# Moving the second convolution's output add from the Vector engine to an accumulating DMA, with early stores of the residual

A Trainium2 kernel in raw Bass, reviewed for correctness before it was run.

## The reference

~~~python
import numpy as np
import jax
import jax.numpy as jnp
def _softmax(x, axis=-1):
    return jax.nn.softmax(x, axis=axis)
def _gelu(x):
    return jax.nn.gelu(x, approximate=True)
def _silu(x):
    return jax.nn.silu(x)
def _sigmoid(x):
    return jax.nn.sigmoid(x)
def _layernorm(x, axis=-1, eps=1e-05):
    m = jnp.mean(x, axis=axis, keepdims=True)
    v = jnp.var(x, axis=axis, keepdims=True)
    return (x - m) / jnp.sqrt(v + eps)
def _scatter_add(tgt, idx, src, axis=0):
    return tgt.at[idx].add(src)
def _segment_sum(src, seg, n):
    return jax.ops.segment_sum(src, seg, n)
kernel_name = 'mk_conv_preact_d2_conv_nchw256_r2_5adcac'
def setup_inputs(seed: int=0):
    np.random.seed(seed)
    _w = jnp.asarray
    def _rec_inputs():
        import jax
        import jax.numpy as jnp
        _gk = jax.random.key(seed)
        x = -0.0003929 + 0.9999 * jax.random.normal(jax.random.fold_in(_gk, 1), (16, 128, 32, 32), jnp.float32)
        return x
    x = _rec_inputs()
    def _L0_conv_setup():
        import jax, jax.numpy as jnp
        import numpy as np
        from jax import lax
        BN_EPS = 1e-05
        key = jax.random.key(seed)
        ks = jax.random.split(key, 4)
        B, C1, H, W = (16, 128, 32, 32)
        E, C2, K = (4, 128, 3)
        x = jax.random.normal(ks[0], (B, C1, H, W), dtype=jnp.float32)
        w_route = jax.random.normal(ks[1], (E, C1), dtype=jnp.float32) * 0.02
        b_route = jnp.zeros((E,), dtype=jnp.float32)
        w_experts = jax.random.normal(ks[2], (E, C2, C1, K, K), dtype=jnp.float32) * 0.02
        bn_gamma = jnp.ones((C2,), dtype=jnp.float32)
        bn_beta = jnp.zeros((C2,), dtype=jnp.float32)
        bn_mean = jnp.zeros((C2,), dtype=jnp.float32)
        bn_var = jnp.ones((C2,), dtype=jnp.float32)
        return {'x': x, 'w_route': w_route, 'b_route': b_route, 'w_experts': w_experts, 'bn_gamma': bn_gamma, 'bn_beta': bn_beta, 'bn_mean': bn_mean, 'bn_var': bn_var}
    _L0_conv_all = _L0_conv_setup()
    _L0_conv_in = {k: v for k, v in _L0_conv_all.items() if k in ('w_route', 'b_route', 'w_experts', 'bn_gamma', 'bn_beta', 'bn_mean', 'bn_var')}
    del _L0_conv_all
    def _L1_conv_setup():
        import jax, jax.numpy as jnp
        import numpy as np
        key = jax.random.key(seed)
        kx, kw = jax.random.split(key)
        x = jax.random.normal(kx, (32, 128, 56, 56), dtype=jnp.float32)
        W = jax.random.normal(kw, (128, 128, 3, 3), dtype=jnp.float32)
        return {'x': x, 'W': W}
    _L1_conv_all = _L1_conv_setup()
    _L1_conv_in = {k: v for k, v in _L1_conv_all.items() if k in ('W',)}
    del _L1_conv_all
    return {'x': x, 'L0_conv_w_route': _L0_conv_in['w_route'], 'L0_conv_b_route': _L0_conv_in['b_route'], 'L0_conv_w_experts': _L0_conv_in['w_experts'], 'L0_conv_bn_gamma': _L0_conv_in['bn_gamma'], 'L0_conv_bn_beta': _L0_conv_in['bn_beta'], 'L0_conv_bn_mean': _L0_conv_in['bn_mean'], 'L0_conv_bn_var': _L0_conv_in['bn_var'], 'L1_conv_W': _L1_conv_in['W']}
def reference(x, L0_conv_w_route, L0_conv_b_route, L0_conv_w_experts, L0_conv_bn_gamma, L0_conv_bn_beta, L0_conv_bn_mean, L0_conv_bn_var, L1_conv_W):
    import jax
    import jax.numpy as jnp
    def _L0_conv_ref(x, w_route, b_route, w_experts, bn_gamma, bn_beta, bn_mean, bn_var):
        import jax, jax.numpy as jnp
        import numpy as np
        from jax import lax
        BN_EPS = 1e-05
        pooled = jnp.mean(x, axis=(2, 3))
        routing = jax.nn.sigmoid(pooled @ w_route.T + b_route)
        E, Co, Ci, kh, kw = w_experts.shape
        w = w_experts.reshape(E * Co, Ci, kh, kw)
        pad = kh // 2
        y = lax.conv_general_dilated(x, w, window_strides=(1, 1), padding=[(pad, pad), (pad, pad)], dimension_numbers=('NCHW', 'OIHW', 'NCHW'))
        B, _, Ho, Wo = y.shape
        y = y.reshape(B, E, Co, Ho, Wo)
        out = jnp.einsum('beohw,be->bohw', y, routing)
        inv = bn_gamma / jnp.sqrt(bn_var + BN_EPS)
        out = out * inv[None, :, None, None] + (bn_beta - bn_mean * inv)[None, :, None, None]
        return jax.nn.silu(out)
    def _L1_conv_ref(x, W):
        import jax, jax.numpy as jnp
        import numpy as np
        Wb = jnp.sign(W)
        out = jax.lax.conv_general_dilated(x, Wb, window_strides=(1, 1), padding=((1, 1), (1, 1)), rhs_dilation=(1, 1), dimension_numbers=('NCHW', 'OIHW', 'NCHW'), feature_group_count=1)
        return out
    def _gn(v, G=32, eps=1e-05):
        B_, C_, H_, W_ = v.shape
        g = v.reshape(B_, G, C_ // G, H_, W_)
        m = jnp.mean(g, axis=(2, 3, 4), keepdims=True)
        s = jnp.var(g, axis=(2, 3, 4), keepdims=True)
        return ((g - m) / jnp.sqrt(s + eps)).reshape(v.shape)
    def _ln_c(v, eps=1e-06):
        m = jnp.mean(v, axis=1, keepdims=True)
        s = jnp.var(v, axis=1, keepdims=True)
        return (v - m) / jnp.sqrt(s + eps)
    def _ln_t(v, eps=1e-05):
        m = jnp.mean(v, axis=-1, keepdims=True)
        s = jnp.var(v, axis=-1, keepdims=True)
        return (v - m) / jnp.sqrt(s + eps)
    def _to_tokens(v):
        B_, C_, H_, W_ = v.shape
        return v.reshape(B_, C_, H_ * W_).transpose(0, 2, 1)
    def _from_tokens(t, like):
        B_, C_, H_, W_ = like.shape
        return t.transpose(0, 2, 1).reshape(B_, C_, H_, W_)
    x = x + _L0_conv_ref(_gn(x), L0_conv_w_route, L0_conv_b_route, L0_conv_w_experts, L0_conv_bn_gamma, L0_conv_bn_beta, L0_conv_bn_mean, L0_conv_bn_var)
    x = x + _L1_conv_ref(_gn(x), L1_conv_W)
    return x
_drawn_inputs = setup_inputs
def setup_inputs(seed=0):
    import zlib
    import numpy as np
    out = dict(_drawn_inputs(seed))
    spreads = {'L0_conv_b_route': (0.0, 0.381),
     'L0_conv_bn_gamma': (1.0, 0.2),
     'L0_conv_bn_beta': (0.0, 0.1),
     'L0_conv_bn_mean': (0.0, 0.1),
     'L0_conv_bn_var': (1.0, 0.2)}
    factors = {'L0_conv_w_route': 52.774}
    for name, (base, spread) in spreads.items():
        noise = np.random.default_rng([zlib.crc32(name.encode()), seed]).standard_normal(out[name].shape)
        drawn = base * np.exp(spread * noise) if base else spread * noise
        out[name] = jnp.asarray(drawn.astype(out[name].dtype))
    for name, factor in factors.items():
        out[name] = (out[name] * factor).astype(out[name].dtype)
    return out
~~~

## The kernel before

This version passed the check below.

~~~python
from contextlib import ExitStack
import numpy as np
import concourse.bass as bass
from concourse import mybir
F32 = mybir.dt.float32
F16 = mybir.dt.float16
ALU = mybir.AluOpType
ACT = mybir.ActivationFunctionType
AX_X = mybir.AxisListType.X
B, C, H, W = 16, 128, 32, 32
E, K = 4, 3
HW = H * W
GROUPS = 32
GSIZE = C // GROUPS
PH, PW = H + 2, W + 2
TILES = H // 2
NU = 4
KCO = K * C
BANK = 512
GN_EPS = 1e-5
BN_EPS = 1e-5
ACT_SCALE = 256.0
MORDER = (0, 2, 1, 3)
G0, G2, G1 = 0, 1, 2
SLOT = (0, 2, 3, 1)
EARLY = 2
LATE = 2
IN, MID = 0, 1
SQ = 32
SG = SQ // GSIZE
WARM = (9, 8)
P_GAMMA, P_BETA, P_MEAN, P_VAR, P_WROUTE, P_BROUTE, P_COLS = 0, 1, 2, 3, 4, 8, 12
def build(nc, x, w_experts, w_sign, params, out):
    x_v = x.rearrange("b c h w -> b c (h w)")
    out_v = out.rearrange("b c h w -> b c (h w)")
    we_v = w_experts.rearrange("p k e x o -> p k e (x o)")
    x_halves = x.rearrange("b c (s h) w -> b s c (h w)", s=2)
    ws_v = w_sign.rearrange("p y x o -> p (y x o)")
    with ExitStack() as ctx:
        def sb(name, shape, dt=F32):
            return ctx.enter_context(nc.sbuf_tensor(name, shape, dt))
        def psum(name, shape):
            return ctx.enter_context(nc.psum_tensor(name, shape, F32))
        def sem(name):
            return ctx.enter_context(nc.semaphore(name))
        X = sb("X", [C, B * HW])
        we = sb("we", [C, E, K, KCO])
        U = [sb(f"U{p}", [C, NU, KCO]) for p in range(2)]
        g02 = sb("g02", [C, KCO])
        scaled = sb("scaled", [C, E - 1, KCO])
        xn = sb("xn", [C, PH, PW])
        V = [sb(f"V{p}", [C, NU, TILES, PW]) for p in range(2)]
        m2s = sb("m2s", [C, BANK])
        m12 = sb("m12", [C, 2, BANK])
        y = sb("y", [C, H, W])
        hn = sb("hn", [C, HW])
        hi = [sb(f"hi{p}", [C, PH, PW], F16) for p in range(2)]
        lo = [sb(f"lo{p}", [C, PH, PW], F16) for p in range(2)]
        ws_raw = sb("ws_raw", [C, K * KCO])
        ws_pos = sb("ws_pos", [C, K * KCO], F16)
        ws_neg = sb("ws_neg", [C, K * KCO], F16)
        ws = sb("ws", [C, K * KCO], F16)
        prm = sb("prm", [C, P_COLS])
        ones = sb("ones", [C, C])
        nhalf = sb("nhalf", [C, 2])
        bn_ve = sb("bn_ve", [C, 1])
        bn_rs = sb("bn_rs", [C, 1])
        bn_scale = sb("bn_scale", [C, 1])
        bn_mscale = sb("bn_mscale", [C, 1])
        bn_shift = sb("bn_shift", [C, 1])
        stat = sb("stat", [C, 2 * SQ])
        halves = sb("halves", [C, 2, 6])
        nmean = sb("nmean", [C, 2])
        statT = sb("statT", [C, 2 * SQ])
        gsumT = sb("gsumT", [C, SG])
        dev2T = sb("dev2T", [C, SQ])
        spreadT = sb("spreadT", [C, SQ])
        gspreadT = sb("gspreadT", [C, SG])
        normT = sb("normT", [C, 3 * SQ])
        norm = sb("norm", [C, 3 * SQ])
        rstd = sb("rstd", [C, 2])
        gbias = sb("gbias", [C, 2])
        mean, var = stat[:, 0:2], stat[:, SQ:SQ + 2]
        ve, ngmean, dev_in = norm[:, 0:2], norm[:, SQ:SQ + 2], norm[:, 2 * SQ + IN:2 * SQ + IN + 1]
        contrib = sb("contrib", [C, E])
        pooled = sb("pooled", [C, E])
        bshare = sb("bshare", [C, E])
        wroute = sb("wroute", [C, E])
        junk = sb("junk", [C, HW])
        th = sb("th", [C, E])
        warm_out = sb("warm_out", [C, 1])
        hsum = sb("hsum", [C, 1])
        route = [sb(f"route{p}", [C, E]) for p in range(2)]
        pm = [psum(f"pm{k}", [C, BANK]) for k in range(NU)]
        pc = psum("pc", [C, 2, BANK])
        ps_route = psum("ps_route", [C, BANK])
        ps_warm = psum("ps_warm", [C, BANK])
        ps_logits = ps_route[:, 0:E]
        x_loaded = [sem("x_loaded0"), sem("x_loaded1")]
        x_half_loaded = sem("x_half_loaded")
        we_loaded = [sem(f"we_loaded{g}") for g in range(K)]
        ws_loaded = sem("ws_loaded")
        prm_loaded = sem("prm_loaded")
        stored = sem("stored")
        zeroed = sem("zeroed")
        bn_ve_ready = sem("bn_ve_ready")
        bn_rs_ready = sem("bn_rs_ready")
        bn_ready = sem("bn_ready")
        ws_ready = sem("ws_ready")
        mean_in_ready = sem("mean_in_ready")
        mean_mid_ready = sem("mean_mid_ready")
        nmean_in_ready = sem("nmean_in_ready")
        nmean_mid_ready = sem("nmean_mid_ready")
        var_in_ready = sem("var_in_ready")
        var_mid_ready = sem("var_mid_ready")
        statT_ready = sem("statT_ready")
        gsumT_ready = sem("gsumT_ready")
        dev2T_ready = sem("dev2T_ready")
        spreadT_ready = sem("spreadT_ready")
        gspreadT_ready = sem("gspreadT_ready")
        normT_ready = sem("normT_ready")
        norm_ready = sem("norm_ready")
        rstd_ready = sem("rstd_ready")
        gbias_ready = sem("gbias_ready")
        contrib_ready = sem("contrib_ready")
        pooled_ready = sem("pooled_ready")
        plogits_ready = sem("plogits_ready")
        route_prm_ready = sem("route_prm_ready")
        tanh_ready = sem("tanh_ready")
        route_ready = sem("route_ready")
        xn_ready = sem("xn_ready")
        scaled_ready = sem("scaled_ready")
        summed = sem("summed")
        v_pool_ready = sem("v_pool_ready")
        v_ready = sem("v_ready")
        mix_first = sem("mix_first")
        mixed = sem("mixed")
        kernel_ready = sem("kernel_ready")
        m_ready = sem("m_ready")
        m2_copied = sem("m2_copied")
        m12_ready = sem("m12_ready")
        y_ready = sem("y_ready")
        silu_ready = sem("silu_ready")
        h_ready = sem("h_ready")
        hn_ready = sem("hn_ready")
        hi_ready = sem("hi_ready")
        lo_ready = sem("lo_ready")
        conv_ready = sem("conv_ready")
        out_ready = sem("out_ready")
        def img(i):
            return X[:, bass.ts(i, HW)]
        def has(i):
            return not isinstance(i, int) or 0 <= i < B
        def wait(eng, s, n):
            if not isinstance(n, int) or n > 0:
                eng.wait_ge(s, n)
        def at(i, n):
            return isinstance(i, int) and i == n
        def apart(eng):
            eng.wait_ge(prm_loaded, 16)
        def chained(t):
            return has(t + 2) or has(t)
        def is_early(i):
            return isinstance(i, int) and i < EARLY
        def mixed_before(i):
            return (E - 1) * (2 * i if is_early(i) else i + EARLY)
        def out_parts(i):
            if i == B - 1:
                return ((BANK, BANK + BANK // 2), (0, BANK), (BANK + BANK // 2, HW))
            return ((0, BANK), (BANK, HW))
        def conv_psum(first, last):
            bank = first // BANK
            if last - first < BANK and last == HW:
                return pm[0][:, 0:last - first]
            return pc[:, bank, first - bank * BANK:last - bank * BANK]
        def sums_before(i):
            if isinstance(i, int) and i > B - LATE:
                return B - LATE + sum(len(out_parts(j)) for j in range(B - LATE, i))
            return i
        def transform_rows(k):
            return ((0, 2, ALU.subtract), (1, 2, ALU.add), (2, 1, ALU.subtract), (1, 3, ALU.subtract))[k]
        def pipeline(eng, step):
            lo_t, hi_t = 2, B - 2
            for t in range(-2, lo_t):
                step(t, t % 2)
            with eng.Fori(lo_t, hi_t - 1, 2) as t:
                step(t, 0)
                step(t + 1, 1)
            for t in range(hi_t, B + 2):
                step(t, t % 2)
        block = ctx.enter_context(nc.Block())
        @block.sync
        def _(sp):
            def load(i, p):
                sp.dma_start(img(i), x_v[i, :, :]).then_inc(x_loaded[p], 16)
            sp.dma_start(img(0)[:, 0:BANK], x_halves[0, 0, :, :]).then_inc(x_half_loaded, 16)
            sp.dma_start(img(0)[:, BANK:HW], x_halves[0, 1, :, :]).then_inc(x_loaded[0], 16)
            sp.dma_start(prm[:], params).then_inc(prm_loaded, 16)
            for slot, row in ((G0, 0), (G2, 2), (G1, 1)):
                sp.dma_start(we[:, :, slot, :], we_v[:, row, :, :]).then_inc(we_loaded[slot], 16)
            load(1, 1)
            sp.dma_start(ws_raw[:], ws_v).then_inc(ws_loaded, 16)
            with sp.Fori(2, B - 1, 2) as i:
                for p in range(2):
                    sp.wait_ge(x_loaded[p], i * 8)
                    load(i + p, p)
            with sp.Fori(0, B - LATE) as i:
                sp.wait_ge(out_ready, i + 1)
                sp.dma_start(out_v[i, :, :], img(i)).then_inc(stored, 16)
            for i in range(B - LATE, B):
                for n, (first, last) in enumerate(out_parts(i)):
                    sp.wait_ge(out_ready, sums_before(i) + n + 1)
                    sp.dma_start(out_v[i, :, first:last], img(i)[:, first:last]).then_inc(stored, 16)
            sp.wait_ge(stored, 16 * sums_before(B))
        @block.gpsimd
        def _(pool):
            nc.gpsimd.memset(nhalf[:], -0.5).then_inc(zeroed, 1)
            nc.gpsimd.memset(ones[:], 1.0).then_inc(zeroed, 1)
            for buf in (xn, *hi, *lo):
                nc.gpsimd.memset(buf[:, 0:PH:PH - 1, :], 0.0).then_inc(zeroed, 1)
                nc.gpsimd.memset(buf[:, 1:PH - 1, 0:PW:PW - 1], 0.0).then_inc(zeroed, 1)
            nc.gpsimd.memset(stat[:], 0.0).then_inc(zeroed, 1)
            for p in range(2):
                nc.gpsimd.memset(V[p][:].rearrange("p k t w -> p (k t) w")[:, :, 0:PW:PW - 1], 0.0).then_inc(zeroed, 1)
            pool.wait_ge(zeroed, 1)
            pool.wait_ge(bn_ve_ready, 1)
            nc.gpsimd.tensor_tensor(bn_rs[:], bn_ve[:], nhalf[:, 0:1], ALU.pow).then_inc(bn_rs_ready, 1)
            def first_transform(k):
                pool.wait_ge(xn_ready, 1)
                a, b, op = transform_rows(k)
                nc.gpsimd.tensor_tensor(V[0][:, k, :, 1:1 + W], xn[:, a:a + H - 1:2, 1:1 + W],
                                        xn[:, b:b + H - 1:2, 1:1 + W], op).then_inc(v_pool_ready, 1)
            def sum_g2(i):
                pool.wait_ge(mix_first, K + i if i > 0 else 2)
                for e in range(1, E):
                    pool.wait_ge(scaled_ready, (E - 1) * i + e)
                    if e > 1:
                        pool.wait_ge(summed, (E - 1) * i + e - 1)
                    nc.gpsimd.tensor_tensor(U[i][:, G2, :], U[i][:, G2, :], scaled[:, e - 1, :], ALU.add) \
                      .then_inc(summed, 1)
            def compare_weights(w, op):
                pool.wait_ge(ws_loaded, 16)
                nc.gpsimd.tensor_scalar(w[:], ws_raw[:], 0.0, None, op).then_inc(ws_ready, 1)
            def norm_power(t):
                if chained(t):
                    pool.wait_ge(norm_ready, t + 3)
                    nc.gpsimd.tensor_tensor(rstd[:], ve, nhalf[:], ALU.pow).then_inc(rstd_ready, 1)
            def first_low_part():
                pool.wait_ge(hn_ready, 1)
                pool.wait_ge(hi_ready, 1)
                nc.gpsimd.tensor_tensor(lo[0][:, 1:1 + H, 1:1 + W], hn[:].rearrange("p (h w) -> p h w", h=H),
                                        hi[0][:, 1:1 + H, 1:1 + W], ALU.subtract).then_inc(lo_ready, 1)
            def step(t, p):
                if at(t, 1):
                    first_low_part()
                if at(t, -1):
                    first_transform(2)
                    sum_g2(0)
                    first_transform(1)
                    first_transform(3)
                if at(t, 0):
                    compare_weights(ws_pos, ALU.is_gt)
                    sum_g2(1)
                    compare_weights(ws_neg, ALU.is_lt)
                    pool.wait_ge(ws_ready, 2)
                    nc.gpsimd.tensor_tensor(ws[:], ws_pos[:], ws_neg[:], ALU.subtract).then_inc(ws_ready, 1)
                norm_power(t)
            pipeline(pool, step)
        @block.tensor
        def _(pe):
            def warm(products):
                for n in range(products):
                    nc.tensor.matmul(ps_warm[:, 0:C], ones[:], ones[:], start=True, stop=True)
            def route_logits(i):
                if has(i):
                    pe.wait_ge(pooled_ready, i + 1)
                    nc.tensor.matmul(ps_logits, ones[:], pooled[:], start=True, stop=True) \
                      .then_inc(plogits_ready, 1)
            def condconv_row(t, p, n):
                if not has(t):
                    return
                k = MORDER[n]
                if at(t, 0):
                    if n == 0:
                        pe.wait_ge(v_ready, 1)
                    else:
                        pe.wait_ge(v_pool_ready, n)
                else:
                    pe.wait_ge(v_ready, NU * t + n + 1 - (NU - 1))
                if k == 0:
                    pe.wait_ge(mixed, mixed_before(t) + E - 1)
                elif k == 2:
                    pe.wait_ge(kernel_ready, 3 * t + 2)
                elif k == 1:
                    pe.wait_ge(kernel_ready, 3 * t + 3)
                if k == 2:
                    wait(pe, m2_copied, t)
                elif k == 1:
                    wait(pe, m12_ready, 2 * t)
                else:
                    wait(pe, y_ready, 2 * t - (1 if k == 0 else 0))
                for kx in range(K):
                    mm = nc.tensor.matmul(pm[k][:], U[p][:, SLOT[k], kx * C:(kx + 1) * C],
                                          V[p][:, k, :, kx:kx + W], start=(kx == 0), stop=(kx == K - 1))
                mm.then_inc(m_ready, 1)
            def product(p, part, tap, first, last):
                ky, kx = tap // K, tap % K
                mm = nc.tensor.matmul(conv_psum(first, last), ws[:, tap * C:(tap + 1) * C],
                                      (hi, lo)[part][p][:, first // W + ky:last // W + ky, kx:kx + W],
                                      start=(part == 0 and tap == 0), stop=(part == 1 and tap == K * K - 1))
                if part == 1 and tap == K * K - 1:
                    mm.then_inc(conv_ready, 1)
            def sign_conv(i, p):
                pe.wait_ge(hi_ready, i + 1)
                wait(pe, out_ready, i)
                for part in range(2):
                    if part == 1:
                        pe.wait_ge(lo_ready, i + 1)
                    for half in range(2):
                        for tap in range(K * K):
                            product(p, part, tap, half * BANK, (half + 1) * BANK)
            def sign_conv_last(p):
                one, two, three = out_parts(B - 1)
                for part, (first, last) in ((0, two), (0, one), (1, one), (1, two), (0, three), (1, three)):
                    if part == 0 and (first, last) == two:
                        pe.wait_ge(hi_ready, B)
                        pe.wait_ge(out_ready, sums_before(B - 1) - 1)
                    if part == 0 and (first, last) == one:
                        pe.wait_ge(hi_ready, B + 1)
                        pe.wait_ge(out_ready, sums_before(B - 1))
                    if part == 1 and (first, last) == one:
                        pe.wait_ge(lo_ready, B)
                    if part == 0 and (first, last) == three:
                        pe.wait_ge(y_ready, 2 * B)
                    for tap in range(K * K):
                        product(p, part, tap, first, last)
            def step(t, p):
                if at(t, -2) or at(t, -1):
                    if at(t, -1):
                        warm(WARM[0])
                    route_logits(t + 1)
                    if at(t, -1):
                        warm(WARM[1])
                    return
                for n in range(NU):
                    condconv_row(t, p, n)
                    if n == (2 if at(t, 0) else NU - 1 if at(t, 1) else 1):
                        route_logits(t + 1)
                if at(t, 1):
                    pe.wait_ge(ws_ready, 3)
                if at(t, B):
                    sign_conv_last(1 - p)
                elif has(t - 1):
                    sign_conv(t - 1, 1 - p)
            pe.wait_ge(zeroed, 2)
            pe.wait_ge(prm_loaded, 16)
            pipeline(pe, step)
        @block.scalar
        def _(act):
            def stats_in(i, p):
                if has(i):
                    apart(act)
                    act.wait_ge(x_loaded[p], 16 * (i // 2 + 1) if isinstance(i, int) else 8 * (i - p) + 16)
                    wait(act, statT_ready, i)
                    nc.scalar.activation(junk[:], img(i), ACT.Identity, scale=1.0 / HW,
                                         accum_out=mean[:, IN:IN + 1]).then_inc(mean_in_ready, 1)
                    act.wait_ge(mean_in_ready, i + 1)
                    channel_var(i, IN, nmean_in_ready, var_in_ready)
            def stats_mid(i):
                if has(i) and not at(i, B - 1):
                    act.wait_ge(mean_mid_ready, i + 1)
                    act.wait_ge(statT_ready, i + 2)
                    channel_var(i, MID, nmean_mid_ready, var_mid_ready)
            def channel_var(i, col, nmean_ready, var_ready):
                c = slice(col, col + 1)
                nc.scalar.activation(nmean[:, c], mean[:, c], ACT.Copy, scale=-HW ** -0.5).then_inc(nmean_ready, 1)
                apart(act)
                act.wait_ge(nmean_ready, i + 1)
                nc.scalar.activation(junk[:], img(i), ACT.Square, bias=nmean[:, c], scale=HW ** -0.5,
                                     accum_out=var[:, c]).then_inc(var_ready, 1)
            def normalise(i):
                if has(i):
                    apart(act)
                    act.wait_ge(gbias_ready, i + 1)
                    nc.scalar.activation(xn[:, 1:1 + H, 1:1 + W],
                                         img(i).rearrange("p (h w) -> p h w", h=H), ACT.Identity,
                                         bias=gbias[:, IN:IN + 1], scale=rstd[:, IN:IN + 1]).then_inc(xn_ready, 1)
            def routing(i, p):
                if has(i):
                    act.wait_ge(plogits_ready, i + 1)
                    nc.scalar.activation(th[:], ps_logits, ACT.Tanh, scale=0.5).then_inc(tanh_ready, 1)
                    act.wait_ge(tanh_ready, i + 1)
                    if not isinstance(i, int) or i >= 2:
                        act.wait_ge(mixed, mixed_before(i - 1))
                    nc.scalar.activation(route[p][:], th[:], ACT.Copy, bias=0.5, scale=0.5).then_inc(route_ready, 1)
            def mix(i, p):
                if not has(i):
                    return
                act.wait_ge(route_ready, i + 1)
                wait(act, m_ready, NU * (i - 1))
                def expert0(first, last):
                    nc.scalar.activation(U[p][:, first:last + 1, :].rearrange("p k n -> p (k n)"),
                                         we[:, 0, first:last + 1, :].rearrange("p k n -> p (k n)"), ACT.Copy,
                                         scale=route[p][:, 0:1]).then_inc(mix_first, 1)
                def scale_g2(e):
                    nc.scalar.activation(scaled[:, e - 1, :], we[:, e, G2, :], ACT.Copy,
                                         scale=route[p][:, e:e + 1]).then_inc(scaled_ready, 1)
                if at(i, 0):
                    act.wait_ge(we_loaded[G0], 16)
                    expert0(G0, G0)
                    act.wait_ge(we_loaded[G2], 16)
                    expert0(G2, G2)
                    scale_g2(1)
                    act.wait_ge(we_loaded[G1], 16)
                    expert0(G1, G1)
                    scale_g2(2)
                    scale_g2(3)
                else:
                    expert0(G0, G1)
                    if is_early(i):
                        act.wait_ge(summed, (E - 1) * i)
                        for e in range(1, E):
                            scale_g2(e)
            def split(i, p):
                split_hi(i, p)
                split_hn(i)
            def split_hi(i, p):
                if has(i):
                    apart(act)
                    act.wait_ge(gbias_ready, i + 3)
                    for first, last in ((0, H // 2 + 1), (H // 2 + 1, H)) if at(i, B - 1) else ((0, H),):
                        nc.scalar.activation(hi[p][:, 1 + first:1 + last, 1:1 + W],
                                             img(i).rearrange("p (h w) -> p h w", h=H)[:, first:last, :], ACT.Identity,
                                             bias=gbias[:, MID:MID + 1], scale=rstd[:, MID:MID + 1]) \
                          .then_inc(hi_ready, 1)
            def split_hn(i):
                if has(i):
                    nc.scalar.activation(hn[:], img(i), ACT.Identity, bias=gbias[:, MID:MID + 1],
                                         scale=rstd[:, MID:MID + 1]).then_inc(hn_ready, 1)
            def copy_m2(i):
                if has(i):
                    act.wait_ge(m_ready, NU * i + 2)
                    wait(act, m12_ready, 2 * i)
                    nc.scalar.activation(m2s[:], pm[2][:], ACT.Copy, scale=0.5).then_inc(m2_copied, 1)
            def silu(i):
                if at(i, B - 1):
                    for odd in range(2):
                        act.wait_ge(y_ready, 2 * i + 1 + odd)
                        nc.scalar.activation(y[:, odd:H:2, :], y[:, odd:H:2, :], ACT.Silu, bias=bn_shift[:, 0:1],
                                             scale=bn_scale[:, 0:1]).then_inc(silu_ready, 1)
                elif has(i):
                    act.wait_ge(y_ready, 2 * i + 2)
                    nc.scalar.activation(y[:], y[:], ACT.Silu, bias=bn_shift[:, 0:1],
                                         scale=bn_scale[:, 0:1]).then_inc(silu_ready, 1)
            def step(t, p):
                if at(t, 1):
                    copy_m2(t)
                    split_hi(t - 1, 1 - p)
                    normalise(t + 1)
                    split_hn(t - 1)
                else:
                    normalise(t + 1)
                if at(t, 0):
                    copy_m2(t)
                routing(t + 1, 1 - p)
                mix(t + 1, 1 - p)
                if at(t, B - 1):
                    split(t - 1, 1 - p)
                    copy_m2(t)
                elif not at(t, 0) and not at(t, 1):
                    copy_m2(t)
                    split(t - 1, 1 - p)
                if at(t, 1):
                    silu(t)
                if not at(t, -2):
                    stats_in(t + 2, p)
                if at(t, 0):
                    act.wait_ge(bn_ready, 4)
                if not at(t, 1):
                    silu(t)
                stats_mid(t)
            act.wait_ge(zeroed, 1)
            nc.scalar.activation(warm_out[:], nhalf[:, 0:1], ACT.Silu)
            act.wait_ge(zeroed, 15)
            pipeline(act, step)
        @block.vector
        def _(dve):
            v = nc.vector
            def chain_start(t):
                if not chained(t):
                    return
                n = t + 3
                groups = lambda ap: ap.rearrange("p (g k) -> p g k", k=GSIZE)
                spread_out = lambda ap: ap[:].unsqueeze(2).to_broadcast([C, SG, GSIZE])
                devT = normT[:, 2 * SQ:3 * SQ]
                if has(t + 2):
                    dve.wait_ge(var_in_ready, t + 3)
                if has(t):
                    dve.wait_ge(mean_mid_ready, t + 1)
                    dve.wait_ge(var_mid_ready, t + 1)
                v.transpose(statT[:], stat[:]).then_inc(statT_ready, 1)
                dve.wait_ge(statT_ready, n)
                v.tensor_reduce(gsumT[:], groups(statT[:, 0:SQ]), AX_X, ALU.add).then_inc(gsumT_ready, 1)
                dve.wait_ge(gsumT_ready, n)
                v.scalar_tensor_tensor(out=groups(devT), in0=spread_out(gsumT), scalar=-1.0 / GSIZE,
                                       in1=groups(statT[:, 0:SQ]), op0=ALU.mult, op1=ALU.add) \
                 .then_inc(normT_ready, 1)
                v.tensor_scalar(groups(normT[:, SQ:2 * SQ]), spread_out(gsumT), -1.0 / GSIZE, None, ALU.mult) \
                 .then_inc(normT_ready, 1)
                dve.wait_ge(normT_ready, 3 * n - 2)
                v.tensor_tensor(dev2T[:], devT, devT, ALU.mult).then_inc(dev2T_ready, 1)
                dve.wait_ge(dev2T_ready, n)
                v.tensor_tensor(spreadT[:], dev2T[:], statT[:, SQ:2 * SQ], ALU.add).then_inc(spreadT_ready, 1)
                dve.wait_ge(spreadT_ready, n)
                v.tensor_reduce(gspreadT[:], groups(spreadT[:]), AX_X, ALU.add).then_inc(gspreadT_ready, 1)
                dve.wait_ge(gspreadT_ready, n)
                v.tensor_scalar(groups(normT[:, 0:SQ]), spread_out(gspreadT), 1.0 / (GSIZE * ACT_SCALE ** 2),
                                GN_EPS / ACT_SCALE ** 2, ALU.mult, ALU.add).then_inc(normT_ready, 1)
                dve.wait_ge(normT_ready, 3 * n)
                v.transpose(norm[:], normT[:]).then_inc(norm_ready, 1)
            def chain_end(t):
                if not chained(t):
                    return
                dve.wait_ge(rstd_ready, t + 3)
                v.tensor_tensor(gbias[:], ngmean, rstd[:], ALU.mult).then_inc(gbias_ready, 1)
                if has(t + 2):
                    v.tensor_scalar(contrib[:], wroute[:], dev_in, rstd[:, IN:IN + 1], ALU.mult, ALU.mult) \
                     .then_inc(contrib_ready, 1)
                    dve.wait_ge(contrib_ready, t + 3)
                    v.tensor_tensor(pooled[:], contrib[:], bshare[:], ALU.add).then_inc(pooled_ready, 1)
            def transform(i, p, k):
                if not has(i):
                    return
                if k == MORDER[0]:
                    dve.wait_ge(xn_ready, i + 1)
                    wait(dve, m_ready, NU * (i - 1))
                a, b, op = transform_rows(k)
                v.tensor_tensor(V[p][:, k, :, 1:1 + W], xn[:, a:a + H - 1:2, 1:1 + W],
                                xn[:, b:b + H - 1:2, 1:1 + W], op).then_inc(v_ready, 1)
            def mix_row(i, g):
                n = mixed_before(i) + (E - 1) * (g == G1)
                dve.wait_ge(mix_first, 1 if i == 0 and g == G0 else i + K)
                dve.wait_ge(we_loaded[g], 16)
                for e in range(1, E):
                    if e > 1:
                        dve.wait_ge(mixed, n + e - 1)
                    v.scalar_tensor_tensor(out=U[i][:, g, :], in0=we[:, e, g, :], scalar=route[i][:, e:e + 1],
                                           in1=U[i][:, g, :], op0=ALU.mult, op1=ALU.add).then_inc(mixed, 1)
            def mix(i, p, e):
                if has(i):
                    if e == 1:
                        dve.wait_ge(mix_first, i + K)
                    else:
                        dve.wait_ge(mixed, mixed_before(i) + e - 1)
                    u = U[p][:, 0:K, :].rearrange("p k n -> p (k n)")
                    v.scalar_tensor_tensor(out=u, in0=we[:, e, :, :].rearrange("p k n -> p (k n)"),
                                           scalar=route[p][:, e:e + 1], in1=u, op0=ALU.mult, op1=ALU.add) \
                     .then_inc(mixed, 1)
            def kernel_rows(i, p):
                if has(i):
                    dve.wait_ge(mixed, mixed_before(i + 1))
                    if is_early(i):
                        dve.wait_ge(summed, (E - 1) * (i + 1))
                    v.tensor_tensor(g02[:], U[p][:, G0, :], U[p][:, G2, :], ALU.add).then_inc(kernel_ready, 1)
                    dve.wait_ge(kernel_ready, 3 * i + 1)
                    v.tensor_tensor(U[p][:, SLOT[2], :], g02[:], U[p][:, G1, :], ALU.subtract).then_inc(kernel_ready, 1)
                    v.tensor_tensor(U[p][:, SLOT[1], :], g02[:], U[p][:, G1, :], ALU.add).then_inc(kernel_ready, 1)
            def low_part(i, p):
                if has(i):
                    dve.wait_ge(hn_ready, i + 1)
                    dve.wait_ge(hi_ready, B + 1 if at(i, B - 1) else i + 1)
                    v.tensor_tensor(lo[p][:, 1:1 + H, 1:1 + W], hn[:].rearrange("p (h w) -> p h w", h=H),
                                    hi[p][:, 1:1 + H, 1:1 + W], ALU.subtract).then_inc(lo_ready, 1)
            def inverse(i, part):
                if not has(i):
                    return
                rows = y[:].rearrange("p (t two) w -> p two t w", two=2)
                view = lambda ap: ap.rearrange("p (t w) -> p t w", t=TILES)
                if part == 0:
                    dve.wait_ge(m2_copied, i + 1)
                    dve.wait_ge(m_ready, NU * i + 3)
                    wait(dve, y_ready, 2 * i)
                    for half, op in ((0, ALU.add), (1, ALU.subtract)):
                        v.scalar_tensor_tensor(out=m12[:, half, :], in0=pm[1][:], scalar=0.5, in1=m2s[:],
                                               op0=ALU.mult, op1=op).then_inc(m12_ready, 1)
                elif part == 1:
                    dve.wait_ge(m12_ready, 2 * i + 1)
                    v.tensor_tensor(rows[:, 0, :, :], view(m12[:, 0, :]), view(pm[0][:]), ALU.add).then_inc(y_ready, 1)
                else:
                    dve.wait_ge(m12_ready, 2 * i + 2)
                    dve.wait_ge(m_ready, NU * i + 4)
                    v.tensor_tensor(rows[:, 1, :, :], view(m12[:, 1, :]), view(pm[3][:]), ALU.subtract) \
                     .then_inc(y_ready, 1)
            def half_stats(i, half, ready):
                v.bn_stats(halves[:, half, :], img(i)[:, half * BANK:(half + 1) * BANK]).then_inc(ready, 1)
            def residual_last():
                dve.wait_ge(silu_ready, B + 1)
                for half in range(2):
                    part = img(B - 1)[:, half * BANK:(half + 1) * BANK]
                    rows = y[:, half * (H // 2):(half + 1) * (H // 2), :].rearrange("p h w -> p (h w)")
                    v.tensor_tensor(part, rows, part, ALU.add).then_inc(h_ready, 1)
                for half, ready in ((0, mean_mid_ready), (1, nmean_mid_ready)):
                    dve.wait_ge(h_ready, B + half)
                    half_stats(B - 1, half, ready)
                dve.wait_ge(mean_mid_ready, B)
                dve.wait_ge(nmean_mid_ready, B)
                v.bn_aggr(stat[:, MID:MID + SQ + 1:SQ], halves[:]).then_inc(var_mid_ready, 1)
            def residual(i):
                if at(i, B - 1):
                    residual_last()
                elif has(i):
                    dve.wait_ge(silu_ready, i + 1)
                    v.scalar_tensor_tensor(out=img(i), in0=y[:].rearrange("p h w -> p (h w)"), scalar=1.0, in1=img(i),
                                           op0=ALU.mult, op1=ALU.add, accum_out=hsum[:]).then_inc(h_ready, 1)
                    dve.wait_ge(h_ready, i + 1)
                    v.tensor_scalar(mean[:, MID:MID + 1], hsum[:], 1.0 / HW, None, ALU.mult).then_inc(mean_mid_ready, 1)
            def output(i):
                if has(i):
                    dve.wait_ge(conv_ready, 2 * i + 2)
                    v.scalar_tensor_tensor(out=img(i), in0=pc[:].rearrange("p a n -> p (a n)"),
                                           scalar=1.0 / ACT_SCALE, in1=img(i), op0=ALU.mult, op1=ALU.add) \
                     .then_inc(out_ready, 1)
            def output_part(i, n):
                first, last = out_parts(i)[n]
                dve.wait_ge(conv_ready, 2 * i + 1 + n)
                part = img(i)[:, first:last]
                v.scalar_tensor_tensor(out=part, in0=conv_psum(first, last), scalar=1.0 / ACT_SCALE, in1=part,
                                       op0=ALU.mult, op1=ALU.add) \
                 .then_inc(out_ready, 1)
            def step(t, p):
                if at(t, -2):
                    chain_start(t)
                    batch_norm_parameters()
                elif at(t, -1):
                    first_kernels()
                elif at(t, 0):
                    first_image()
                elif at(t, 1):
                    second_image()
                elif at(t, B):
                    output_part(B - 2, 0)
                    chain_end(B - 1)
                    output_part(B - 2, 1)
                    low_part(B - 1, 1 - p)
                elif at(t, B + 1):
                    for n in range(len(out_parts(B - 1))):
                        output_part(B - 1, n)
                else:
                    output(t - 2)
                    chain_end(t - 1)
                    for k in MORDER:
                        transform(t + 1, 1 - p, k)
                    mix(t + 1, 1 - p, 1)
                    mix(t + 1, 1 - p, 2)
                    if at(t, B - 1):
                        low_part(t - 1, 1 - p)
                    for part in range(3):
                        inverse(t, part)
                    if not at(t, B - 1):
                        low_part(t - 1, 1 - p)
                    residual(t)
                    mix(t + 1, 1 - p, 3)
                    kernel_rows(t + 1, 1 - p)
                    chain_start(t)
            def first_kernels():
                chain_end(-2)
                transform(0, 0, 0)
                mix_row(0, G0)
                mix_row(0, G1)
                kernel_rows(0, 0)
                chain_start(-1)
                dve.wait_ge(v_pool_ready, 3)
                chain_end(-1)
            def first_image():
                transform(1, 1, 0)
                transform(1, 1, 2)
                inverse(0, 0)
                inverse(0, 1)
                mix_row(1, G0)
                inverse(0, 2)
                mix_row(1, G1)
                kernel_rows(1, 1)
                residual(0)
                transform(1, 1, 1)
                transform(1, 1, 3)
                chain_start(0)
            def second_image():
                inverse(1, 0)
                chain_end(0)
                inverse(1, 1)
                inverse(1, 2)
                for k in MORDER:
                    transform(2, 0, k)
                mix(2, 0, 1)
                mix(2, 0, 2)
                residual(1)
                mix(2, 0, 3)
                kernel_rows(2, 0)
                chain_start(1)
                dve.wait_ge(lo_ready, 1)
            def batch_norm_parameters():
                dve.wait_ge(bn_rs_ready, 1)
                v.tensor_tensor(bn_scale[:], bn_rs[:], prm[:, P_GAMMA:P_GAMMA + 1], ALU.mult).then_inc(bn_ready, 1)
                dve.wait_ge(bn_ready, 1)
                v.tensor_tensor(bn_mscale[:], bn_scale[:], prm[:, P_MEAN:P_MEAN + 1], ALU.mult).then_inc(bn_ready, 1)
                dve.wait_ge(bn_ready, 2)
                v.tensor_tensor(bn_shift[:], prm[:, P_BETA:P_BETA + 1], bn_mscale[:], ALU.subtract) \
                 .then_inc(bn_ready, 1)
                v.tensor_scalar(bn_scale[:], bn_scale[:], 1.0 / ACT_SCALE, None, ALU.mult).then_inc(bn_ready, 1)
            dve.wait_ge(zeroed, 15)
            dve.wait_ge(x_half_loaded, 16)
            half_stats(0, 0, mean_in_ready)
            dve.wait_ge(x_loaded[0], 16)
            half_stats(0, 1, nmean_in_ready)
            dve.wait_ge(mean_in_ready, 1)
            dve.wait_ge(nmean_in_ready, 1)
            v.bn_aggr(stat[:, IN:IN + SQ + 1:SQ], halves[:]).then_inc(var_in_ready, 1)
            dve.wait_ge(prm_loaded, 16)
            v.tensor_scalar(bn_ve[:], prm[:, P_VAR:P_VAR + 1], BN_EPS, None, ALU.add).then_inc(bn_ve_ready, 1)
            v.tensor_scalar(bshare[:], prm[:, P_BROUTE:P_BROUTE + E], 1.0 / C, None, ALU.mult) \
             .then_inc(route_prm_ready, 1)
            v.tensor_scalar(wroute[:], prm[:, P_WROUTE:P_WROUTE + E], 1.0 / ACT_SCALE, None, ALU.mult) \
             .then_inc(route_prm_ready, 1)
            dve.wait_ge(route_prm_ready, 2)
            pipeline(dve, step)
def kernel(x, L0_conv_w_route, L0_conv_b_route, L0_conv_w_experts, L0_conv_bn_gamma, L0_conv_bn_beta,
           L0_conv_bn_mean, L0_conv_bn_var, L1_conv_W):
    import concourse.bacc as bacc
    from concourse.bass_utils import run_bass_kernel_spmd
    lay = np.ascontiguousarray
    bn = [np.asarray(a)[:, None] for a in (L0_conv_bn_gamma, L0_conv_bn_beta, L0_conv_bn_mean, L0_conv_bn_var)]
    params = bn + [np.asarray(L0_conv_w_route).T, np.broadcast_to(np.asarray(L0_conv_b_route)[None, :], (C, E))]
    arrays = {
        "x": lay(x),
        "w_experts": lay(np.transpose(np.asarray(L0_conv_w_experts), (2, 3, 0, 4, 1))),
        "w_sign": lay(np.transpose(np.asarray(L1_conv_W), (1, 2, 3, 0))),
        "params": lay(np.concatenate(params, axis=1)),
    }
    nc = bacc.Bacc("TRN2", target_bir_lowering=False, num_devices=1)
    args = [nc.dram_tensor(n, a.shape, mybir.dt.from_np(a.dtype), kind="ExternalInput").ap() for n, a in arrays.items()]
    out = nc.dram_tensor("out", (B, C, H, W), F32, kind="ExternalOutput").ap()
    build(nc, *args, out)
    r = run_bass_kernel_spmd(nc, [arrays], core_ids=[0])
    return r.results[0]["out"]
~~~

## The change

For the first fourteen images, the Vector engine no longer adds the sign convolution to the residual. The sync queue stores the residual to `out` as soon as `h_ready` allows. The Scalar engine scales the PSUM result into one of two `conv2` buffers, and a GpSimd DMA with `accum_op=ALU.add` adds that buffer onto the stored image in DRAM. The last two images keep the split Vector path, so the tail stays short.

~~~diff
--- before.py
+++ after.py
@@ -53,8 +53,9 @@
         m2s = sb("m2s", [C, BANK])
         m12 = sb("m12", [C, 2, BANK])
         y = sb("y", [C, H, W])
         hn = sb("hn", [C, HW])
+        conv2 = [sb(f"conv2_{p}", [C, HW]) for p in range(2)]
         hi = [sb(f"hi{p}", [C, PH, PW], F16) for p in range(2)]
         lo = [sb(f"lo{p}", [C, PH, PW], F16) for p in range(2)]
         ws_raw = sb("ws_raw", [C, K * KCO])
         ws_pos = sb("ws_pos", [C, K * KCO], F16)
@@ -101,8 +102,10 @@
         we_loaded = [sem(f"we_loaded{g}") for g in range(K)]
         ws_loaded = sem("ws_loaded")
         prm_loaded = sem("prm_loaded")
         stored = sem("stored")
+        evacuated = sem("evacuated")
+        added = [sem("added0"), sem("added1")]
         zeroed = sem("zeroed")
         bn_ve_ready = sem("bn_ve_ready")
         bn_rs_ready = sem("bn_rs_ready")
         bn_ready = sem("bn_ready")
@@ -173,11 +176,9 @@
             if last - first < BANK and last == HW:
                 return pm[0][:, 0:last - first]
             return pc[:, bank, first - bank * BANK:last - bank * BANK]
         def sums_before(i):
-            if isinstance(i, int) and i > B - LATE:
-                return B - LATE + sum(len(out_parts(j)) for j in range(B - LATE, i))
-            return i
+            return sum(len(out_parts(j)) for j in range(B - LATE, i))
         def transform_rows(k):
             return ((0, 2, ALU.subtract), (1, 2, ALU.add), (2, 1, ALU.subtract), (1, 3, ALU.subtract))[k]
         def pipeline(eng, step):
             lo_t, hi_t = 2, B - 2
@@ -204,15 +205,17 @@
                 for p in range(2):
                     sp.wait_ge(x_loaded[p], i * 8)
                     load(i + p, p)
             with sp.Fori(0, B - LATE) as i:
-                sp.wait_ge(out_ready, i + 1)
+                sp.wait_ge(h_ready, i + 1)
                 sp.dma_start(out_v[i, :, :], img(i)).then_inc(stored, 16)
             for i in range(B - LATE, B):
                 for n, (first, last) in enumerate(out_parts(i)):
                     sp.wait_ge(out_ready, sums_before(i) + n + 1)
                     sp.dma_start(out_v[i, :, first:last], img(i)[:, first:last]).then_inc(stored, 16)
-            sp.wait_ge(stored, 16 * sums_before(B))
+            sp.wait_ge(stored, 16 * (B - LATE + sums_before(B)))
+            for p in range(2):
+                sp.wait_ge(added[p], 16 * (B - LATE) // 2)
         @block.gpsimd
         def _(pool):
             nc.gpsimd.memset(nhalf[:], -0.5).then_inc(zeroed, 1)
             nc.gpsimd.memset(ones[:], 1.0).then_inc(zeroed, 1)
@@ -244,16 +247,22 @@
             def norm_power(t):
                 if chained(t):
                     pool.wait_ge(norm_ready, t + 3)
                     nc.gpsimd.tensor_tensor(rstd[:], ve, nhalf[:], ALU.pow).then_inc(rstd_ready, 1)
+            def add_output(i, p):
+                if has(i) and not at(i, B - 1) and not at(i, B - 2):
+                    pool.wait_ge(stored, 16 * i + 16)
+                    pool.wait_ge(evacuated, i + 1)
+                    nc.gpsimd.dma_start(out_v[i, :, :], conv2[p][:], accum_op=ALU.add).then_inc(added[p], 16)
             def first_low_part():
                 pool.wait_ge(hn_ready, 1)
                 pool.wait_ge(hi_ready, 1)
                 nc.gpsimd.tensor_tensor(lo[0][:, 1:1 + H, 1:1 + W], hn[:].rearrange("p (h w) -> p h w", h=H),
                                         hi[0][:, 1:1 + H, 1:1 + W], ALU.subtract).then_inc(lo_ready, 1)
             def step(t, p):
                 if at(t, 1):
                     first_low_part()
+                add_output(t - 2, p)
                 if at(t, -1):
                     first_transform(2)
                     sum_g2(0)
                     first_transform(1)
@@ -311,9 +320,9 @@
                 if part == 1 and tap == K * K - 1:
                     mm.then_inc(conv_ready, 1)
             def sign_conv(i, p):
                 pe.wait_ge(hi_ready, i + 1)
-                wait(pe, out_ready, i)
+                wait(pe, evacuated, i)
                 for part in range(2):
                     if part == 1:
                         pe.wait_ge(lo_ready, i + 1)
                     for half in range(2):
@@ -323,9 +332,9 @@
                 one, two, three = out_parts(B - 1)
                 for part, (first, last) in ((0, two), (0, one), (1, one), (1, two), (0, three), (1, three)):
                     if part == 0 and (first, last) == two:
                         pe.wait_ge(hi_ready, B)
-                        pe.wait_ge(out_ready, sums_before(B - 1) - 1)
+                        wait(pe, out_ready, sums_before(B - 1) - 1)
                     if part == 0 and (first, last) == one:
                         pe.wait_ge(hi_ready, B + 1)
                         pe.wait_ge(out_ready, sums_before(B - 1))
                     if part == 1 and (first, last) == one:
@@ -420,8 +429,15 @@
                     if is_early(i):
                         act.wait_ge(summed, (E - 1) * i)
                         for e in range(1, E):
                             scale_g2(e)
+            def evacuate(i, p):
+                if has(i) and not at(i, B - 1) and not at(i, B - 2):
+                    act.wait_ge(conv_ready, 2 * i + 2)
+                    if not isinstance(i, int) or i >= 2:
+                        act.wait_ge(added[p], i * 8 if isinstance(i, int) and p == 0 else (i - p) * 8)
+                    nc.scalar.activation(conv2[p][:], pc[:].rearrange("p a n -> p (a n)"), ACT.Copy,
+                                         scale=1.0 / ACT_SCALE).then_inc(evacuated, 1)
             def split(i, p):
                 split_hi(i, p)
                 split_hn(i)
             def split_hi(i, p):
@@ -452,8 +468,9 @@
                     act.wait_ge(y_ready, 2 * i + 2)
                     nc.scalar.activation(y[:], y[:], ACT.Silu, bias=bn_shift[:, 0:1],
                                          scale=bn_scale[:, 0:1]).then_inc(silu_ready, 1)
             def step(t, p):
+                evacuate(t - 2, p)
                 if at(t, 1):
                     copy_m2(t)
                     split_hi(t - 1, 1 - p)
                     normalise(t + 1)
@@ -613,14 +630,8 @@
                     v.scalar_tensor_tensor(out=img(i), in0=y[:].rearrange("p h w -> p (h w)"), scalar=1.0, in1=img(i),
                                            op0=ALU.mult, op1=ALU.add, accum_out=hsum[:]).then_inc(h_ready, 1)
                     dve.wait_ge(h_ready, i + 1)
                     v.tensor_scalar(mean[:, MID:MID + 1], hsum[:], 1.0 / HW, None, ALU.mult).then_inc(mean_mid_ready, 1)
-            def output(i):
-                if has(i):
-                    dve.wait_ge(conv_ready, 2 * i + 2)
-                    v.scalar_tensor_tensor(out=img(i), in0=pc[:].rearrange("p a n -> p (a n)"),
-                                           scalar=1.0 / ACT_SCALE, in1=img(i), op0=ALU.mult, op1=ALU.add) \
-                     .then_inc(out_ready, 1)
             def output_part(i, n):
                 first, last = out_parts(i)[n]
                 dve.wait_ge(conv_ready, 2 * i + 1 + n)
                 part = img(i)[:, first:last]
@@ -645,9 +656,8 @@
                 elif at(t, B + 1):
                     for n in range(len(out_parts(B - 1))):
                         output_part(B - 1, n)
                 else:
-                    output(t - 2)
                     chain_end(t - 1)
                     for k in MORDER:
                         transform(t + 1, 1 - p, k)
                     mix(t + 1, 1 - p, 1)
~~~

## The check

The check is the build for the chip, then a run in the instruction-level simulator with its race detector on. The run must end, and the outputs must be finite and agree with the reference within bounds. The ways it can end:

A. it passes
B. a data race: two accesses to the same memory (SBUF, PSUM or DRAM) that nothing orders, a PSUM bank conflict among them
C. a semaphore race: a wait that different increments can meet, or an increment or clear that is not ordered with a wait and can change what the wait sees
D. deadlock or hang: instructions wait on each other for ever, whether the build finds the cycle, the simulator stops, or the run times out
E. NaN or inf turns up in an output or on the way
F. wrong values: finite, but they differ from the reference by more than the check allows
G. a read of memory that was never written or still holds another tile's data, or an access out of bounds
H. the build refuses the kernel: no space, an operand or instruction that the hardware rules do not allow, or a check of the builder such as low-precision accumulation
I. the chip stops the program with an error

## The review, before the run

**PSUM `pc`.** PE writes it in `sign_conv`, and ScalarE reads it in `evacuate` after `act.wait_ge(conv_ready, 2 * i + 2)`. PE reuses it only after `wait(pe, evacuated, i)`. `evacuate(13)` at t=15 brings the count to 14, which `sign_conv(14)` needs. Images 14 and 15 go through `output_part`; `sums_before` gives 0, 2 and 5, so PE's waits of 1 and 2 on `out_ready` match. Safe.

**Ordering that `output` used to give.** DVE no longer waits on `conv_ready` in steady state, so reuse of `hi` and `lo` needs a new reason.
- ScalarE runs `evacuate(t - 2, p)` first in each step, so it has seen convolution i-1 finish before `split_hi(i)` overwrites `hi[p]`.
- `low_part` waits on `hn_ready`, which ScalarE raises after that same wait, so `lo[p]` is covered.
- At t=16 the evacuation is skipped, but image 13 was already seen at t=15, and it was the last user of parity 1.
- `transform` keeps its own `m_ready` wait for `V`.

**`conv2`.** ScalarE rewrites `conv2[p]` after `added[p]` reaches 8(i-p).
- That is 0 for images 0 and 1, 16 for images 2 and 3, and 96 for images 12 and 13.
- The next DMA on `added[p]` follows that evacuation, so only one is ever outstanding per semaphore.
- The final waits of 112 equal seven DMAs of 16 each.

**`img(i)`.** After the residual nothing writes images 0 to 13, so storing at `h_ready >= i + 1` is safe.

**Deadlock.** ScalarE step t waits for PE step t-1. That needs only ScalarE, DVE and pool work from step t-1 or earlier. The pool's waits at step t need ScalarE and DVE work up to step t and earlier stores. No cycle found, including t=1 and t=2.

**Space and legality.** `conv2` adds 8 KiB per partition to about 162 KiB. The DMA chapter of the Trainium skill permits accumulation only in GpSimd-issued DMAs, which this is. fp32 goes to fp32, and the scale matches the old path.

**`stored`, the least trusted place.** Previously its only wait was for the grand total, which no subset of stores can reach. Now the pool does `pool.wait_ge(stored, 16 * i + 16)` for every image, while SP issues all fourteen stores on that one semaphore. SP paces them only by `sp.wait_ge(h_ready, i + 1)` and never waits for an earlier store to finish.

Take i=0.
- The pool reaches `add_output(0)` at step 2, after `norm_power(1)`.
- `norm_power(1)` waits on `chain_start(1)`, which DVE issues after `residual(1)`. So `h_ready` is already 2 and store 1 may be in flight.
- `stored >= 16` can then be met by 8 increments of store 0 and 8 of store 1, or by store 1 alone.
- `residual(2)` does not depend on this pool wait either, so store 2 may contribute too. Only store 3 onwards is held back, through `norm_power(2)` and `chain_end(2)`.

The same holds for each later image that has another store behind it. The DMA chapter says exactly this: completion is not FIFO per issuing engine, and two DMAs in flight on one semaphore make an intermediate count ambiguous. The accumulate could then read `out[i]` before its store has landed.

The kernel's loads show the proper form: two semaphores `x_loaded[p]`, with `sp.wait_ge(x_loaded[p], i * 8)` before each reuse. That wait protects no buffer, since each `img` slot is loaded once; it only keeps the counts unambiguous. `added` follows the same form, but `stored` does not.

A step has far more work than one 512 KiB store, so values would probably come out right. A detector that works from ordering should still reject the wait. The unordered DRAM accesses to `out[i]` are the consequence, so a data-race report is the second candidate. A pass is possible if stores on one queue are taken to complete in order.

Chances: A 20%, B 10%, C 61%, D 2%, E 1%, F 2%, G 1%, H 2%, I 1%.

Forecast: C

## The result

The version failed with a semaphore race.

~~~text
SemaphoreRace: Pool (I-203) waits for semaphore $108 stored >= 16, which can be met by SP (I-113) (incremented it to 16) and also by SP (I-113) (incremented it to 32): on hardware the wait may pass after either.
~~~

## The repair

A later version passed the same check. Against the failing version:

~~~diff
--- before.py
+++ after.py
@@ -105,6 +105,7 @@
         stored = sem("stored")
         evacuated = sem("evacuated")
         added = [sem("added0"), sem("added1")]
+        h_stored = [sem("h_stored0"), sem("h_stored1")]
         zeroed = sem("zeroed")
         bn_ve_ready = sem("bn_ve_ready")
         bn_rs_ready = sem("bn_rs_ready")
@@ -205,14 +206,16 @@
                 for p in range(2):
                     sp.wait_ge(x_loaded[p], i * 8)
                     load(i + p, p)
-            with sp.Fori(0, B - LATE) as i:
+            for i in range(B - LATE):
+                if i >= 2:
+                    sp.wait_ge(added[i % 2], 16 * (i // 2))
                 sp.wait_ge(h_ready, i + 1)
-                sp.dma_start(out_v[i, :, :], img(i)).then_inc(stored, 16)
+                sp.dma_start(out_v[i, :, :], img(i)).then_inc(h_stored[i % 2], 16)
             for i in range(B - LATE, B):
                 for n, (first, last) in enumerate(out_parts(i)):
                     sp.wait_ge(out_ready, sums_before(i) + n + 1)
                     sp.dma_start(out_v[i, :, first:last], img(i)[:, first:last]).then_inc(stored, 16)
-            sp.wait_ge(stored, 16 * (B - LATE + sums_before(B)))
+            sp.wait_ge(stored, 16 * sums_before(B))
             for p in range(2):
                 sp.wait_ge(added[p], 16 * (B - LATE) // 2)
         @block.gpsimd
@@ -250,7 +253,7 @@
                     nc.gpsimd.tensor_tensor(rstd[:], ve, nhalf[:], ALU.pow).then_inc(rstd_ready, 1)
             def add_output(i, p):
                 if has(i) and not at(i, B - 1) and not at(i, B - 2):
-                    pool.wait_ge(stored, 16 * i + 16)
+                    pool.wait_ge(h_stored[p], 16 * (i // 2 + 1) if isinstance(i, int) else 8 * (i - p) + 16)
                     pool.wait_ge(evacuated, i + 1)
                     nc.gpsimd.dma_start(out_v[i, :, :], conv2[p][:], accum_op=ALU.add).then_inc(added[p], 16)
             def first_low_part():
~~~

## Which parts matter

Each of these was run through the same check:

- only the part of the repair at lines 108 to 108 (from `zeroed = sem("zeroed")`) of the failing version: failed with a semaphore race, as before
- only the part of the repair at lines 215 to 215 (from `sp.wait_ge(stored, 16 * (B - LATE + sums_before(B)))`) of the failing version: failed with a semaphore race, as before
- the repair without its part at lines 208 to 210 (from `with sp.Fori(0, B - LATE) as i:`) of the failing version: deadlocked ("DeadlockException: Deadlock detected! / simulate(): machine quiescent with 14 timeline(s) still parked — deadlock: /   core 0 I-1330: parked on SemWait { wait: SyncWait { sync_type: semaphore, id: 132, ant_name: Some("rstd_ready"), wait_mode: sem_ge_reg, wait_value: None, wait_reg: Some("DVE_tmp_1250") }, receive_overhead_ns: 7 }")
- the repair without its part at lines 215 to 215 (from `sp.wait_ge(stored, 16 * (B - LATE + sums_before(B)))`) of the failing version: deadlocked ("DeadlockException: Deadlock detected! / simulate(): machine quiescent with 5 timeline(s) still parked — deadlock: /   core 0 I-147: parked on SemWait { wait: SyncWait { sync_type: semaphore, id: 108, ant_name: Some("stored"), wait_mode: sem_ge_imm, wait_value: Some(304), wait_reg: None }, receive_overhead_ns: 0 }")
- the repair without its part at lines 253 to 253 (from `pool.wait_ge(stored, 16 * i + 16)`) of the failing version: deadlocked ("DeadlockException: Deadlock detected! / simulate(): machine quiescent with 14 timeline(s) still parked — deadlock: /   core 0 I-100: parked on SemWait { wait: SyncWait { sync_type: semaphore, id: 110, ant_name: Some("added0"), wait_mode: sem_ge_imm, wait_value: Some(16), wait_reg: None }, receive_overhead_ns: 0 }")

## Why

**The fault.** SP and the pool disagree about what a count on `stored` means. SP issues fourteen stores on that one semaphore:

`sp.wait_ge(h_ready, i + 1)`
`sp.dma_start(out_v[i, :, :], img(i)).then_inc(stored, 16)`

Nothing in this loop waits for an earlier store to finish. `h_ready` says only that the residual is in SBUF. The pool reads an intermediate count as "store i has landed":

`pool.wait_ge(stored, 16 * i + 16)`

**How the message arises.** The value is 16 only for i = 0, that is `add_output(0)` at t = 2, the first step of the pool's loop. Before it, in step 1, the pool ran `norm_power(1)`. That needs `chain_start(1)`, which DVE issues after `residual(1)`. So `h_ready` is already 2, and SP is free to issue store 1.

Stores 0 and 1 come from the same instruction, I-113 in the message, on two trips. They raise `stored` to 16 and to 32. The wait for 16 can be met with increments of either, and the checker rejects it. It reports this first case; the waits for later images have the same form, but no message about them is shown.

**The version before.** It also put every store on `stored`, but its only wait was for the grand total, which no subset of stores can reach. The change kept a wait for the total and added waits on a sequence of intermediate values.

**The repair.** Three connected edits matter:
- Store i increments `h_stored[i % 2]`.
- The pool waits on `h_stored[p]` for 16(i // 2 + 1).
- `sp.wait_ge(added[i % 2], 16 * (i // 2))` holds store i back until the accumulate for image i - 2 has completed, and so until the pool's wait for store i - 2 has passed.

By this arithmetic only one store per semaphore can be outstanding against an unpassed wait. This is a cure: a count of 16 on `h_stored[0]` can come only from store 0. Splitting the semaphore without the `added` wait would leave stores 0 and 2 ambiguous in the same way (not run).

**What the parts show.** The declaration alone, or the final-wait edit alone, still fails with the semaphore race. The store-loop, pool-wait and final-wait parts must go together, since leaving one out separates a wait from its increments:
- Without the store-loop part, nothing increments `h_stored`. The pool would stop in `add_output(0)`, which precedes `norm_power` in its step. DVE's `chain_end` wait on `rstd_ready`, shown parked, lies behind that.
- Without the pool-wait part, SP's store loop comes before its tail stores. At i = 2 SP parks on `added0` >= 16, which `add_output(0)` would raise. The pool still waits there for `stored`, which SP increments only after the loop.
- Without the final-wait part, SP waits for 16 * (14 + 5) = 304, while only the five tail stores, 80, still count on `stored`.

The final-wait edit is therefore bookkeeping for the move. The accumulates' completion is still covered by the unchanged final waits on `added`.

**Not settled.** The store-loop part changes `Fori` to `range`, the semaphore, and the `added` wait all at once. No run separates these, so whether the unrolling is needed is unknown. `evacuate`, `conv2`, the `sums_before` rewrite and the PE waits were not touched by the repair.

## On a chip

It could do harm on a chip: the Trainium skill's page "DMA: Bandwidth & Descriptors" reports on trn2 that a wait on a semaphore shared by two DMAs in flight passed before the earlier one had fully landed, and that a plain write landing inside an accumulate's read and write is lost. Here that would leave parts of `out[i]` without the residual or without the convolution. No chip run of this kernel is shown, and the timing may usually hide it.

## The review in hindsight

The review was right, and named the very wait in the message. The deciding step was to count `h_ready` at the moment the pool reaches `add_output(0)`: "`h_ready` is already 2 and store 1 may be in flight". From there it gave the ways to reach 16 without store 0 complete.

Comparing the old and new uses of `stored` also helped: per-image waits joined the grand-total wait, with no pacing on SP. The contrast with `x_loaded[p]`, which has two semaphores and a wait before each reuse, points to the form the repair took, though the repair paces by `added` rather than by the store's own semaphore. No flaw shows in its account of `stored`.

## What to carry to other kernels

When a semaphore that was only waited on for its grand total gains waits on intermediate values, recheck every DMA that increments it. If a later DMA on it can be issued before an earlier one has completed, an intermediate count does not say which has landed. Alternating semaphores need a matching wait that holds back each reuse at least until the previous DMA's full count has arrived. Move every increment and every wait together, the final total included, because a half-moved semaphore can deadlock, as three of the runs here did.
